# A change to a kernel

A Trainium2 kernel in Tile for eight cores. Each change is traced through the code before it is run; then its result is given, and at the end why.

## The inputs

From the reference program:

~~~python
kernel_name = 'mk_sandwich_d1_jaxref_r8_e17496'
~~~

The reference program's inputs, by name, type and shape, before any split over the cores:

~~~text
L0_attn_x: bfloat16 [8, 256, 128]
L0_attn_w_in: bfloat16 [384, 128]
L0_attn_b_in: bfloat16 [384]
L0_attn_w_out: bfloat16 [128, 128]
L0_attn_b_out: bfloat16 [128]
L0_ffn_centroid: bfloat16 [8, 128]
L0_ffn_Wg: bfloat16 [8, 128, 342]
L0_ffn_bg: bfloat16 [8, 342]
L0_ffn_W1: bfloat16 [8, 128, 342]
L0_ffn_b1: bfloat16 [8, 342]
L0_ffn_W2: bfloat16 [8, 342, 128]
L0_ffn_b2: bfloat16 [8, 128]
~~~

## The kernel

This version passes the check below.

~~~python
import concourse.bass as bass
from concourse import mybir
from concourse.masks import make_identity
F32 = mybir.dt.float32
BF16 = mybir.dt.bfloat16
ALU = mybir.AluOpType
ACT = mybir.ActivationFunctionType
B, L, D = 8, 256, 128
NE, H = 8, 342
NC3, HC = 3, 114
EPS = 1e-5
FILL_A, FILL_B = 12, 2
DVE_ACC = ((3, 1), (5, 1))
def input_shard_spec():
    return {"L0_attn_x": (("core_a", "core_b", "hbm"), None, None)}
def kernel(tc, ins, outs):
    nc = tc.nc
    out = outs[0]
    with (
        tc.sbuf_pool(name="const", bufs=1) as cp,
        tc.sbuf_pool(name="work", bufs=2) as wp,
        tc.psum_pool(name="pgu", bufs=6) as pgu,
        tc.psum_pool(name="py", bufs=2) as py,
    ):
        mine = cp.tile([128, 2, D], BF16, name="mine")
        every = cp.tile([128, B, 2 * D], BF16, name="every")
        with tc.manual_schedule():
            compute(tc, ins, cp, wp, pgu, py, mine)
        with tc.collective(replica_groups=[list(range(8))], shared_outs=[every[:]], sems=1) as coll:
            (recv,) = coll.sems
            coll.remote_dma_broadcast_einops(every[:], mine[:].rearrange("p j d -> p (j d)"), remote_sem=recv, repeat="R p f -> S p R f")
            coll.wait_inc(recv, 16, acquire=[every[:]])
        nc.sync.dma_start(out=out[:, :, :].rearrange("b (p j) d -> p b (j d)", j=2), in_=every[:])
def compute(tc, ins, cp, wp, pgu, py, mine):
    nc = tc.nc
    x_d = ins["L0_attn_x"]
    w_in, b_in = ins["L0_attn_w_in"], ins["L0_attn_b_in"]
    w_out, b_out = ins["L0_attn_w_out"], ins["L0_attn_b_out"]
    cen_d = ins["L0_ffn_centroid"]
    wg_d, bg_d = ins["L0_ffn_Wg"], ins["L0_ffn_bg"]
    w1_d, b1_d = ins["L0_ffn_W1"], ins["L0_ffn_b1"]
    w2_d, b2_d = ins["L0_ffn_W2"], ins["L0_ffn_b2"]
    V, S, P, G = nc.vector, nc.scalar, nc.tensor, nc.gpsimd
    RNG = range(2)
    def const(shape, dt, name):
        return cp.tile(shape, dt, name=name)
    x = const([128, 2, D], BF16, "x")
    wo = const([128, D], BF16, "wo")
    wv = const([128, D], BF16, "wv")
    bv = const([128, 1], BF16, "bv")
    bo = const([128, 1], BF16, "bo")
    wv_src = w_in[:, :].rearrange("(h s) i -> h s i", s=24)
    nc.sync.dma_start(out=x[:], in_=x_d[0].rearrange("(p j) d -> p j d", j=2))
    nc.sync.dma_start(out=wo[:], in_=w_out[:, :])
    nc.sync.dma_start(out=wv[:], in_=wv_src[:, 16:24, :])
    nc.sync.dma_start(out=bv[:], in_=b_in[:].rearrange("(h s) -> h s", s=24)[:, 16:24])
    nc.sync.dma_start(out=bo[:], in_=b_out[:].rearrange("(p o) -> p o", o=1))
    wg = const([128, NE, H], BF16, "wg")
    w1 = const([128, NE, H], BF16, "w1")
    w2 = const([HC + 1, NE, NC3, D], BF16, "w2")
    for e in range(0, NE, 2):
        nc.sync.dma_start(out=wg[:, e:e + 2, :], in_=wg_d[e:e + 2].rearrange("e d h -> d e h"))
        nc.sync.dma_start(out=w1[:, e:e + 2, :], in_=w1_d[e:e + 2].rearrange("e d h -> d e h"))
        nc.sync.dma_start(out=w2[:HC, e:e + 2], in_=w2_d[e:e + 2].rearrange("e (p c) d -> p e c d", c=NC3))
    idf = const([128, 128], F32, "idf")
    make_identity(nc, idf[:])
    cen = const([NE, D], BF16, "cen")
    bgn = const([NE, H], BF16, "bgn")
    b1n = const([NE, H], BF16, "b1n")
    G.dma_start(out=bgn[:], in_=bg_d[:, :])
    G.dma_start(out=b1n[:], in_=b1_d[:, :])
    G.dma_start(out=cen[:], in_=cen_d[:, :])
    G.dma_start(out=w2[HC:HC + 1, :, 0, :], in_=b2_d[:, :].rearrange("(o e) d -> o e d", o=1))
    iota_i = const([128, NE], mybir.dt.int32, "iota_i")
    G.iota(iota_i[:], [[1, NE]], base=0, channel_multiplier=0)
    half = const([128, 4], F32, "half")
    G.memset(half[:], 0.5)
    quart = const([128, 128], F32, "quart")
    G.memset(quart[:], 0.25)
    iota_f = const([128, NE], F32, "iota_f")
    G.tensor_copy(iota_f[:], iota_i[:])
    junk = const([128, 512], BF16, "junk")
    V.memset(junk[:], 0.0)
    eps = const([128, 1], F32, "eps")
    V.memset(eps[:], EPS)
    warm = const([128, 1], F32, "warm")
    S.activation(warm[:], eps[:], ACT.Sqrt)
    hb = [[const([HC + (c == 0), 2, D], BF16, f"hb{i}{c}") for c in range(NC3)] for i in RNG]
    for i in RNG:
        V.memset(hb[i][0][96:HC + 1], 1.0)
    cb = const([128, 128], BF16, "cb")
    V.tensor_scalar(cb[:], idf[:], 1.0 / D, None, ALU.subtract)
    idb = const([128, 128], BF16, "idb")
    V.tensor_copy(idb[:], idf[:])
    def bank():
        return pgu.tile([128, 512], F32, name="gu")
    p1, pq, pb, pz0, pz1, wps = [bank()[:, :D] for _ in range(5)] + [bank()]
    pz = [pz0, pz1]
    def fill(n, cols):
        for _ in range(n):
            P.matmul(wps[:, :cols], junk[:, :128], junk[:, :cols], start=True, stop=True)
    fill(4, 512)
    pxt = py.tile([128, 3, D], BF16, name="ye")
    xt = const([128, 2, D], BF16, "xt")
    xst = const([128, 2, 6], F32, "xst")
    mv1 = const([128, 2, 2], F32, "mv1")
    sd1 = const([128, 2], F32, "sd1")
    r1 = const([128, 2], F32, "r1")
    xc = const([128, 2, D], F32, "xc")
    for j in RNG:
        P.transpose(pxt[:, j, :], x[:, j, :], idb[:])
    for j in RNG:
        V.bn_stats(xst[:, j, :], x[:, j, :])
    P.matmul(p1, wo[:], cb[:], start=True, stop=True)
    p1h = const([128, D], BF16, "p1h")
    p1l = const([128, D], BF16, "p1l")
    S.copy(xt[:], pxt[:, 0:2, :])
    S.copy(p1h[:], p1)
    for j in RNG:
        V.bn_aggr(mv1[:, j, :], xst[:, j, :])
    V.tensor_tensor(p1l[:], p1, p1h[:], ALU.subtract)
    wsum = const([128, 1], F32, "wsum")
    wjunk = const([128, D], F32, "wjunk")
    S.activation(wjunk[:], wv[:], ACT.Copy, accum_out=wsum[:])
    S.activation(sd1[:], mv1[:, :, 1], ACT.Sqrt, bias=eps[:, 0:1])
    mh = const([128, 1], BF16, "mh")
    ml = const([128, 1], BF16, "ml")
    V.tensor_scalar(mh[:], wsum[:], -1.0 / D, None, ALU.mult)
    V.scalar_tensor_tensor(ml[:], wsum[:], -1.0 / D, mh[:], ALU.mult, ALU.subtract)
    def bcast(col):
        return col[:, 0:1].to_broadcast([128, 128])
    P.matmul(pq, wv[:], p1h[:], start=True, stop=False)
    P.matmul(pq, wv[:], p1l[:], start=False, stop=False)
    P.matmul(pq, bcast(mh), p1h[:], start=False, stop=False)
    P.matmul(pq, bcast(mh), p1l[:], start=False, stop=False)
    P.matmul(pq, bcast(ml), p1h[:], start=False, stop=True)
    V.reciprocal(r1[:], sd1[:])
    V.tensor_scalar(xc[:, 0, :], x[:, 0, :], mv1[:, 0, 0:1], None, ALU.subtract)
    qh = const([128, D], BF16, "qh")
    ql = const([128, D], BF16, "ql")
    S.copy(qh[:], pq)
    V.tensor_tensor(ql[:], pq, qh[:], ALU.subtract)
    P.matmul(pb, bcast(bv), p1h[:], start=True, stop=False)
    P.matmul(pb, bcast(bv), p1l[:], start=False, stop=False)
    P.matmul(pb, bcast(bo), cb[:], start=False, stop=True)
    bc = const([128, D], F32, "bc")
    S.copy(bc[:], pb)
    for j in RNG:
        P.matmul(pz[j], xt[:, j, :], qh[:], start=True, stop=False)
    for j in RNG:
        P.matmul(pz[j], xt[:, j, :], ql[:], start=False, stop=True)
    V.tensor_scalar(xc[:, 1, :], x[:, 1, :], mv1[:, 1, 0:1], None, ALU.subtract)
    y = const([128, 2, D], F32, "y")
    sq = const([128, 2, D], F32, "sq")
    v2 = const([128, 2], F32, "v2")
    e3 = const([128, 2], F32, "e3")
    sd2 = const([128, 2], F32, "sd2")
    r2 = const([128, 2], F32, "r2")
    x1 = const([128, 2, D], F32, "x1")
    w = const([128, 2, D], F32, "w")
    v3 = const([128, 2], F32, "v3")
    sd3 = const([128, 2], F32, "sd3")
    r3 = const([128, 2], F32, "r3")
    st = const([128, 2, 6], F32, "st")
    mv = const([128, 2, 2], F32, "mv")
    xs = const([128, 2, D], BF16, "xs")
    xl = const([128, 2, D], BF16, "xl")
    xsT = const([128, 2, D], BF16, "xsT")
    xlT = const([128, 2, D], BF16, "xlT")
    ct = const([128, NE], BF16, "ct")
    csq = const([128, NE], F32, "csq")
    bp = const([HC, 2, NC3, NE], F32, "bp")
    fill(FILL_A - 6, 256)
    P.transpose(pxt[:, 2, :NE], cen[:], idb[:NE, :NE])
    for k, bn in enumerate((bgn, b1n)):
        for c in range(NC3):
            o = NE * (1 + k * NC3 + c)
            P.transpose(pxt[:HC, 2, o:o + NE], bn[:, c::NC3], idb[:NE, :NE])
    fill(5, 256)
    for j in RNG:
        V.scalar_tensor_tensor(y[:, j, :], pz[j], r1[:, j:j + 1], bc[:], ALU.mult, ALU.add)
    S.activation(sq[:, 0, :], y[:, 0, :], ACT.Square, scale=D ** -0.5, accum_out=v2[:, 0:1])
    S.activation(sd2[:, 0:1], v2[:, 0:1], ACT.Sqrt, bias=eps[:, 0:1])
    V.bn_stats(st[:, 0, :], y[:, 1, :])
    V.bn_aggr(mv[:, 0, :], st[:, 0, :])
    S.activation(sd2[:, 1:2], mv[:, 0, 1:2], ACT.Sqrt, bias=eps[:, 0:1])
    V.scalar_tensor_tensor(w[:, 0, :], xc[:, 0, :], sd2[:, 0:1], y[:, 0, :], ALU.mult, ALU.add)
    V.tensor_scalar(e3[:, 0:1], v2[:, 0:1], EPS, EPS, ALU.add, ALU.mult)
    V.tensor_scalar(e3[:, 1:2], mv[:, 0, 1:2], EPS, EPS, ALU.add, ALU.mult)
    V.scalar_tensor_tensor(w[:, 1, :], xc[:, 1, :], sd2[:, 1:2], y[:, 1, :], ALU.mult, ALU.add)
    S.activation(sq[:, 0, :], w[:, 0, :], ACT.Square, scale=D ** -0.5, accum_out=v3[:, 0:1])
    S.activation(sd3[:, 0:1], v3[:, 0:1], ACT.Sqrt, bias=e3[:, 0:1])
    V.bn_stats(st[:, 1, :], w[:, 1, :])
    V.tensor_copy(bp[:].rearrange("p k c e -> p (k c e)"), pxt[:HC, 2, NE:7 * NE])
    V.bn_aggr(mv[:, 1, :], st[:, 1, :])
    S.activation(sd3[:, 1:2], mv[:, 1, 1:2], ACT.Sqrt, bias=e3[:, 1:2])
    tl = const([128, 1], F32, "tl")
    S.activation(tl[:], sd3[:, 1:2], ACT.Silu)
    pxs = py.tile([128, 4, D], BF16, name="ye")
    V.tensor_scalar(ct[:], pxt[:, 2, :NE], -2.0, None, ALU.mult)
    V.reciprocal(r2[:], sd2[:])
    for j in RNG:
        V.reciprocal(r3[:, j:j + 1], sd3[:, j:j + 1])
        V.tensor_scalar(xs[:, j, :], w[:, j, :], r3[:, j:j + 1], None, ALU.mult)
    P.transpose(pxs[:, 0, :], xs[:, 0, :], idb[:])
    fill(FILL_B, 128)
    P.transpose(pxs[:, 1, :], xs[:, 1, :], idb[:])
    fill(FILL_B, 128)
    V.tensor_copy(xsT[:], pxs[:, 0:2, :])
    for j in RNG:
        V.scalar_tensor_tensor(xl[:, j, :], w[:, j, :], r3[:, j:j + 1], xs[:, j, :], ALU.mult, ALU.subtract)
    rr = const([128, 2], F32, "rr")
    s2 = const([128, 2], F32, "s2")
    G.tensor_copy(v3[:, 1:2], mv[:, 1, 1:2])
    G.tensor_tensor(rr[:], r3[:], r3[:], ALU.mult)
    G.tensor_tensor(s2[:], v3[:], rr[:], ALU.mult)
    G.tensor_scalar(s2[:], s2[:], float(D), None, ALU.mult)
    G.tensor_tensor(csq[:], ct[:], ct[:], ALU.mult)
    for j in RNG:
        G.tensor_scalar(x1[:, j, :], w[:, j, :], r2[:, j:j + 1], mv1[:, j, 0:1], ALU.mult, ALU.add)
    xsTf = xsT[:].rearrange("p a b -> p (a b)")
    def gate_up(e):
        banks = [bank()[:HC] for _ in range(NC3)]
        for c in range(NC3):
            P.matmul(banks[c][:, :256], wg[:, e, c::NC3], xsTf, start=True, stop=True)
            P.matmul(banks[c][:, 256:], w1[:, e, c::NC3], xsTf, start=True, stop=True)
        return banks
    def glu(e, banks, between=None):
        hs = []
        for c in range(NC3):
            s = wp.tile([HC, 256], BF16, name=f"s{c}")
            S.activation(s[:], banks[c][:, :256], ACT.Silu, bias=bp[:, 0, c, e:e + 1])
            h = hb[e % 2][c]
            V.scalar_tensor_tensor(h[:HC].rearrange("p a b -> p (a b)"), banks[c][:, 256:], bp[:, 1, c, e:e + 1], s[:],
                                   ALU.add, ALU.mult)
            hs.append(h)
            if between:
                between(c)
        return hs
    def down(e, hs):
        ye = py.tile([128, 2, D], F32, name="ye")
        for j in RNG:
            for c in range(NC3):
                P.matmul(ye[:, j, :], hs[c][:, j, :], w2[:HC + (c == 0), e, c, :], start=(c == 0), stop=(c == NC3 - 1))
        return ye
    we = const([128, 2, NE], F32, "we")
    acc = [const([128, D], F32, f"acc{j}") for j in RNG]
    def gather(e, ye):
        for j in RNG:
            if e == NE - 1 or (e, j) in DVE_ACC:
                V.scalar_tensor_tensor(acc[j][:], ye[:, j, :], we[:, j, e:e + 1], acc[j][:], ALU.mult, ALU.add)
            elif e == 0:
                S.activation(acc[j][:], ye[:, j, :], ACT.Copy, scale=we[:, j, e:e + 1])
            else:
                t = wp.tile([128, D], F32, name=f"t{j}")
                S.activation(t[:], ye[:, j, :], ACT.Copy, scale=we[:, j, e:e + 1])
                G.tensor_tensor(acc[j][:], acc[j][:], t[:], ALU.add)
    g0 = gate_up(0)
    for j in RNG:
        P.transpose(pxs[:, 2 + j, :], xl[:, j, :], idb[:])
    V.tensor_copy(xlT[:], pxs[:, 2:4, :])
    prt = py.tile([128, 512], F32, name="ye")
    for j in RNG:
        pj = prt[:, 8 * j:8 * j + 8]
        P.matmul(pj, xsT[:, j, :], ct[:], start=True, stop=False)
        P.matmul(pj, quart[:], csq[:], start=False, stop=False)
        P.matmul(pj, xlT[:, j, :], ct[:], start=False, stop=True)
    g1 = gate_up(1)
    d2 = const([128, 2, NE], F32, "d2")
    top = const([128, 2, 8], F32, "top")
    idx = const([128, 2, 8], mybir.dt.uint32, "idx")
    idxf = const([128, 2, 2], F32, "idxf")
    dist = const([128, 2, 2], F32, "dist")
    df = const([128, 2], F32, "df")
    th = const([128, 2], F32, "th")
    w0 = const([128, 2], F32, "w0")
    msk = const([128, 2, 2, NE], F32, "msk")
    S16 = [128, 2, NE]
    def route_a(c):
        if c == 0:
            for j in RNG:
                V.tensor_scalar(d2[:, j, :], prt[:, j * 8:j * 8 + 8], s2[:, j:j + 1], 1e-12, ALU.add, ALU.max)
            for j in RNG:
                V.max(top[:, j, :], d2[:, j, :])
            for j in RNG:
                V.max_index(idx[:, j, :], top[:, j, :], d2[:, j, :])
            G.tensor_tensor(dist[:], top[:, :, 0:2], half[:].rearrange("p (a b) -> p a b", a=2), ALU.pow)
            G.tensor_tensor(df[:], dist[:, :, 0], dist[:, :, 1], ALU.subtract)
        elif c == 1:
            V.tensor_copy(idxf[:], idx[:, :, 0:2])
        else:
            for k in RNG:
                V.tensor_tensor(msk[:, k], iota_f[:].unsqueeze(1).to_broadcast(S16), idxf[:, :, k:k + 1].to_broadcast(S16), ALU.is_equal)
    def route_b(c):
        if c == 0:
            V.tensor_tensor(msk[:, 0], msk[:, 0], msk[:, 1], ALU.subtract)
            V.tensor_scalar(w0[:], th[:], 0.5, 0.5, ALU.mult, ALU.add)
        elif c == 1:
            V.tensor_tensor(we[:], msk[:, 0], w0[:].unsqueeze(2).to_broadcast(S16), ALU.mult)
        else:
            V.tensor_tensor(we[:], we[:], msk[:, 1], ALU.add)
    hs = glu(0, g0, route_a)
    ye_prev = None
    for e in range(NE):
        ye = down(e, hs)
        if e + 2 < NE:
            g2 = gate_up(e + 2)
        if e == 1:
            S.activation(th[:], df[:], ACT.Tanh, scale=0.5)
        if e + 1 < NE:
            hs = glu(e + 1, g1, route_b if e == 1 else None)
        g1 = g2
        if e > 0:
            gather(e - 1, ye_prev)
        ye_prev = ye
    tl2 = const([128, 1], F32, "tl2")
    S.activation(tl2[:], eps[:], ACT.Sqrt)
    gather(NE - 1, ye_prev)
    fst = const([128, 2, 6], F32, "fst")
    mv4 = const([128, 2, 2], F32, "mv4")
    sd4 = const([128, 2], F32, "sd4")
    r4 = const([128, 2], F32, "r4")
    ac = const([128, 2, D], F32, "ac")
    for j in RNG:
        V.bn_stats(fst[:, j, :], acc[j][:])
    for j in RNG:
        V.bn_aggr(mv4[:, j, :], fst[:, j, :])
        S.activation(sd4[:, j:j + 1], mv4[:, j, 1:2], ACT.Sqrt, bias=eps[:, 0:1])
    for j in RNG:
        V.tensor_scalar(ac[:, j, :], acc[j][:], mv4[:, j, 0:1], None, ALU.subtract)
    for j in RNG:
        V.reciprocal(r4[:, j:j + 1], sd4[:, j:j + 1])
    for j in RNG:
        V.scalar_tensor_tensor(mine[:, j, :], ac[:, j, :], r4[:, j:j + 1], x1[:, j, :], ALU.mult, ALU.add)
~~~

## The check

Each version is built for the chip and then run in the instruction-level simulator with its race detector on. The run must end, and the outputs must be finite and agree with the reference within bounds. A version can fail by a data race, a semaphore race, a deadlock, NaN or inf, wrong values, a read of memory that it has not written, or a refusal by the build. The simulator fills memory that was never written with NaN and refuses most reads of bytes that still belong to an earlier tile. Tile gives a tile its slot at its first write; tiles of one tag take their slots in the order in which the code first writes them, while other ready work may be reordered; a deadlock over slots is found when the kernel is built.

## Change 1, to the kernel above

~~~diff
--- before.py
+++ after.py
@@ -10,7 +10,7 @@
 NC3, HC = 3, 114
 EPS = 1e-5
 FILL_A, FILL_B = 12, 2
-DVE_ACC = ((3, 1), (5, 1))
+DVE_ACC = ((2, 1), (3, 1), (5, 1), (6, 1))
 def input_shard_spec():
     return {"L0_attn_x": (("core_a", "core_b", "hbm"), None, None)}
 def kernel(tc, ins, outs):
@@ -50,9 +50,9 @@
     bv = const([128, 1], BF16, "bv")
     bo = const([128, 1], BF16, "bo")
     wv_src = w_in[:, :].rearrange("(h s) i -> h s i", s=24)
-    nc.sync.dma_start(out=x[:], in_=x_d[0].rearrange("(p j) d -> p j d", j=2))
     nc.sync.dma_start(out=wo[:], in_=w_out[:, :])
     nc.sync.dma_start(out=wv[:], in_=wv_src[:, 16:24, :])
+    nc.sync.dma_start(out=x[:], in_=x_d[0].rearrange("(p j) d -> p j d", j=2))
     nc.sync.dma_start(out=bv[:], in_=b_in[:].rearrange("(h s) -> h s", s=24)[:, 16:24])
     nc.sync.dma_start(out=bo[:], in_=b_out[:].rearrange("(p o) -> p o", o=1))
     wg = const([128, NE, H], BF16, "wg")
@@ -94,12 +94,22 @@
     V.tensor_copy(idb[:], idf[:])
     def bank():
         return pgu.tile([128, 512], F32, name="gu")
-    p1, pq, pb, pz0, pz1, wps = [bank()[:, :D] for _ in range(5)] + [bank()]
+    banks0 = [bank() for _ in range(6)]
+    p1, pq, pb, pz0, pz1 = [t[:, :D] for t in banks0[:5]]
+    wps = banks0[5]
     pz = [pz0, pz1]
     def fill(n, cols):
         for _ in range(n):
             P.matmul(wps[:, :cols], junk[:, :128], junk[:, :cols], start=True, stop=True)
     fill(4, 512)
+    P.matmul(p1, wo[:], cb[:], start=True, stop=True)
+    p1h = const([128, D], BF16, "p1h")
+    p1l = const([128, D], BF16, "p1l")
+    S.copy(p1h[:], p1)
+    wsum = const([128, 1], F32, "wsum")
+    wjunk = const([128, D], F32, "wjunk")
+    S.activation(wjunk[:], wv[:], ACT.Copy, accum_out=wsum[:])
+    V.tensor_tensor(p1l[:], p1, p1h[:], ALU.subtract)
     pxt = py.tile([128, 3, D], BF16, name="ye")
     xt = const([128, 2, D], BF16, "xt")
     xst = const([128, 2, 6], F32, "xst")
@@ -107,39 +117,31 @@
     sd1 = const([128, 2], F32, "sd1")
     r1 = const([128, 2], F32, "r1")
     xc = const([128, 2, D], F32, "xc")
-    for j in RNG:
-        P.transpose(pxt[:, j, :], x[:, j, :], idb[:])
-    for j in RNG:
-        V.bn_stats(xst[:, j, :], x[:, j, :])
-    P.matmul(p1, wo[:], cb[:], start=True, stop=True)
-    p1h = const([128, D], BF16, "p1h")
-    p1l = const([128, D], BF16, "p1l")
-    S.copy(xt[:], pxt[:, 0:2, :])
-    S.copy(p1h[:], p1)
-    for j in RNG:
-        V.bn_aggr(mv1[:, j, :], xst[:, j, :])
-    V.tensor_tensor(p1l[:], p1, p1h[:], ALU.subtract)
-    wsum = const([128, 1], F32, "wsum")
-    wjunk = const([128, D], F32, "wjunk")
-    S.activation(wjunk[:], wv[:], ACT.Copy, accum_out=wsum[:])
-    S.activation(sd1[:], mv1[:, :, 1], ACT.Sqrt, bias=eps[:, 0:1])
     mh = const([128, 1], BF16, "mh")
     ml = const([128, 1], BF16, "ml")
     V.tensor_scalar(mh[:], wsum[:], -1.0 / D, None, ALU.mult)
+    V.bn_stats(xst[:, 0, :], x[:, 0, :])
     V.scalar_tensor_tensor(ml[:], wsum[:], -1.0 / D, mh[:], ALU.mult, ALU.subtract)
+    V.bn_stats(xst[:, 1, :], x[:, 1, :])
+    for j in RNG:
+        V.bn_aggr(mv1[:, j, :], xst[:, j, :])
     def bcast(col):
         return col[:, 0:1].to_broadcast([128, 128])
     P.matmul(pq, wv[:], p1h[:], start=True, stop=False)
+    for j in RNG:
+        P.transpose(pxt[:, j, :], x[:, j, :], idb[:])
+    S.copy(xt[:], pxt[:, 0:2, :])
     P.matmul(pq, wv[:], p1l[:], start=False, stop=False)
     P.matmul(pq, bcast(mh), p1h[:], start=False, stop=False)
     P.matmul(pq, bcast(mh), p1l[:], start=False, stop=False)
     P.matmul(pq, bcast(ml), p1h[:], start=False, stop=True)
-    V.reciprocal(r1[:], sd1[:])
-    V.tensor_scalar(xc[:, 0, :], x[:, 0, :], mv1[:, 0, 0:1], None, ALU.subtract)
     qh = const([128, D], BF16, "qh")
     ql = const([128, D], BF16, "ql")
     S.copy(qh[:], pq)
+    S.activation(sd1[:], mv1[:, :, 1], ACT.Sqrt, bias=eps[:, 0:1])
     V.tensor_tensor(ql[:], pq, qh[:], ALU.subtract)
+    V.reciprocal(r1[:], sd1[:])
+    V.tensor_scalar(xc[:, 0, :], x[:, 0, :], mv1[:, 0, 0:1], None, ALU.subtract)
     P.matmul(pb, bcast(bv), p1h[:], start=True, stop=False)
     P.matmul(pb, bcast(bv), p1l[:], start=False, stop=False)
     P.matmul(pb, bcast(bo), cb[:], start=False, stop=True)
@@ -164,12 +166,19 @@
     st = const([128, 2, 6], F32, "st")
     mv = const([128, 2, 2], F32, "mv")
     xs = const([128, 2, D], BF16, "xs")
-    xl = const([128, 2, D], BF16, "xl")
+    wh = const([128, 2, D], BF16, "wh")
+    wl = const([128, 2, D], BF16, "wl")
     xsT = const([128, 2, D], BF16, "xsT")
-    xlT = const([128, 2, D], BF16, "xlT")
+    wT = const([128, 4, D], BF16, "wT")
     ct = const([128, NE], BF16, "ct")
     csq = const([128, NE], F32, "csq")
     bp = const([HC, 2, NC3, NE], F32, "bp")
+    rr = const([128, 2], F32, "rr")
+    s2 = const([128, 2], F32, "s2")
+    pw = banks0[0][:, :256].bitcast(BF16)
+    prt = banks0[1][:, :16]
+    pc2 = banks0[2][:, :NE]
+    c2b = const([128, NE], F32, "c2b")
     fill(FILL_A - 6, 256)
     P.transpose(pxt[:, 2, :NE], cen[:], idb[:NE, :NE])
     for k, bn in enumerate((bgn, b1n)):
@@ -190,34 +199,37 @@
     V.scalar_tensor_tensor(w[:, 1, :], xc[:, 1, :], sd2[:, 1:2], y[:, 1, :], ALU.mult, ALU.add)
     S.activation(sq[:, 0, :], w[:, 0, :], ACT.Square, scale=D ** -0.5, accum_out=v3[:, 0:1])
     S.activation(sd3[:, 0:1], v3[:, 0:1], ACT.Sqrt, bias=e3[:, 0:1])
+    for j in RNG:
+        G.tensor_copy(wh[:, j, :], w[:, j, :])
+        G.tensor_tensor(wl[:, j, :], w[:, j, :], wh[:, j, :], ALU.subtract)
     V.bn_stats(st[:, 1, :], w[:, 1, :])
-    V.tensor_copy(bp[:].rearrange("p k c e -> p (k c e)"), pxt[:HC, 2, NE:7 * NE])
+    V.reciprocal(r3[:, 0:1], sd3[:, 0:1])
     V.bn_aggr(mv[:, 1, :], st[:, 1, :])
+    V.tensor_scalar(xs[:, 0, :], w[:, 0, :], r3[:, 0:1], None, ALU.mult)
     S.activation(sd3[:, 1:2], mv[:, 1, 1:2], ACT.Sqrt, bias=e3[:, 1:2])
     tl = const([128, 1], F32, "tl")
     S.activation(tl[:], sd3[:, 1:2], ACT.Silu)
-    pxs = py.tile([128, 4, D], BF16, name="ye")
     V.tensor_scalar(ct[:], pxt[:, 2, :NE], -2.0, None, ALU.mult)
+    V.tensor_tensor(csq[:], ct[:], ct[:], ALU.mult)
+    V.reciprocal(r3[:, 1:2], sd3[:, 1:2])
+    V.tensor_scalar(xs[:, 1, :], w[:, 1, :], r3[:, 1:2], None, ALU.mult)
+    V.tensor_copy(bp[:].rearrange("p k c e -> p (k c e)"), pxt[:HC, 2, NE:7 * NE])
+    pxs = py.tile([128, 2, D], BF16, name="ye")
+    for j in RNG:
+        P.transpose(pxs[:, j, :], xs[:, j, :], idb[:])
+        P.transpose(pw[:, 2 * j * D:(2 * j + 1) * D], wh[:, j, :], idb[:])
+        fill(FILL_B, 128)
+    for j in RNG:
+        P.transpose(pw[:, (2 * j + 1) * D:(2 * j + 2) * D], wl[:, j, :], idb[:])
+    P.matmul(pc2, quart[:], csq[:], start=True, stop=True)
+    V.tensor_copy(xsT[:], pxs[:])
+    V.tensor_copy(wT[:].rearrange("p a b -> p (a b)"), pw)
+    V.tensor_copy(c2b[:], pc2)
     V.reciprocal(r2[:], sd2[:])
-    for j in RNG:
-        V.reciprocal(r3[:, j:j + 1], sd3[:, j:j + 1])
-        V.tensor_scalar(xs[:, j, :], w[:, j, :], r3[:, j:j + 1], None, ALU.mult)
-    P.transpose(pxs[:, 0, :], xs[:, 0, :], idb[:])
-    fill(FILL_B, 128)
-    P.transpose(pxs[:, 1, :], xs[:, 1, :], idb[:])
-    fill(FILL_B, 128)
-    V.tensor_copy(xsT[:], pxs[:, 0:2, :])
-    for j in RNG:
-        V.scalar_tensor_tensor(xl[:, j, :], w[:, j, :], r3[:, j:j + 1], xs[:, j, :], ALU.mult, ALU.subtract)
-    rr = const([128, 2], F32, "rr")
-    s2 = const([128, 2], F32, "s2")
     G.tensor_copy(v3[:, 1:2], mv[:, 1, 1:2])
     G.tensor_tensor(rr[:], r3[:], r3[:], ALU.mult)
     G.tensor_tensor(s2[:], v3[:], rr[:], ALU.mult)
     G.tensor_scalar(s2[:], s2[:], float(D), None, ALU.mult)
-    G.tensor_tensor(csq[:], ct[:], ct[:], ALU.mult)
-    for j in RNG:
-        G.tensor_scalar(x1[:, j, :], w[:, j, :], r2[:, j:j + 1], mv1[:, j, 0:1], ALU.mult, ALU.add)
     xsTf = xsT[:].rearrange("p a b -> p (a b)")
     def gate_up(e):
         banks = [bank()[:HC] for _ in range(NC3)]
@@ -229,6 +241,8 @@
         hs = []
         for c in range(NC3):
             s = wp.tile([HC, 256], BF16, name=f"s{c}")
+            if e == 1 and c == 1:
+                S.activation(th[:], df[:], ACT.Tanh, scale=0.5)
             S.activation(s[:], banks[c][:, :256], ACT.Silu, bias=bp[:, 0, c, e:e + 1])
             h = hb[e % 2][c]
             V.scalar_tensor_tensor(h[:HC].rearrange("p a b -> p (a b)"), banks[c][:, 256:], bp[:, 1, c, e:e + 1], s[:],
@@ -257,16 +271,11 @@
                 G.tensor_tensor(acc[j][:], acc[j][:], t[:], ALU.add)
     g0 = gate_up(0)
     for j in RNG:
-        P.transpose(pxs[:, 2 + j, :], xl[:, j, :], idb[:])
-    V.tensor_copy(xlT[:], pxs[:, 2:4, :])
-    prt = py.tile([128, 512], F32, name="ye")
-    for j in RNG:
-        pj = prt[:, 8 * j:8 * j + 8]
-        P.matmul(pj, xsT[:, j, :], ct[:], start=True, stop=False)
-        P.matmul(pj, quart[:], csq[:], start=False, stop=False)
-        P.matmul(pj, xlT[:, j, :], ct[:], start=False, stop=True)
+        P.matmul(prt[:, 8 * j:8 * j + 8], wT[:, 2 * j, :], ct[:], start=True, stop=False)
+        P.matmul(prt[:, 8 * j:8 * j + 8], wT[:, 2 * j + 1, :], ct[:], start=False, stop=True)
     g1 = gate_up(1)
-    d2 = const([128, 2, NE], F32, "d2")
+    S16 = [128, 2, NE]
+    d2 = const(S16, F32, "d2")
     top = const([128, 2, 8], F32, "top")
     idx = const([128, 2, 8], mybir.dt.uint32, "idx")
     idxf = const([128, 2, 2], F32, "idxf")
@@ -275,29 +284,31 @@
     th = const([128, 2], F32, "th")
     w0 = const([128, 2], F32, "w0")
     msk = const([128, 2, 2, NE], F32, "msk")
-    S16 = [128, 2, NE]
+    for j in RNG:
+        V.scalar_tensor_tensor(d2[:, j, :], prt[:, 8 * j:8 * j + 8], r3[:, j:j + 1], c2b[:], ALU.mult, ALU.add)
+    for j in RNG:
+        V.tensor_scalar(d2[:, j, :], d2[:, j, :], s2[:, j:j + 1], 1e-12, ALU.add, ALU.max)
+    for j in RNG:
+        V.max(top[:, j, :], d2[:, j, :])
+    G.tensor_tensor(dist[:], top[:, :, 0:2], half[:].rearrange("p (a b) -> p a b", a=2), ALU.pow)
+    G.tensor_tensor(df[:], dist[:, :, 0], dist[:, :, 1], ALU.subtract)
+    for j in RNG:
+        G.tensor_scalar(x1[:, j, :], w[:, j, :], r2[:, j:j + 1], mv1[:, j, 0:1], ALU.mult, ALU.add)
     def route_a(c):
         if c == 0:
             for j in RNG:
-                V.tensor_scalar(d2[:, j, :], prt[:, j * 8:j * 8 + 8], s2[:, j:j + 1], 1e-12, ALU.add, ALU.max)
-            for j in RNG:
-                V.max(top[:, j, :], d2[:, j, :])
-            for j in RNG:
                 V.max_index(idx[:, j, :], top[:, j, :], d2[:, j, :])
-            G.tensor_tensor(dist[:], top[:, :, 0:2], half[:].rearrange("p (a b) -> p a b", a=2), ALU.pow)
-            G.tensor_tensor(df[:], dist[:, :, 0], dist[:, :, 1], ALU.subtract)
+            V.tensor_copy(idxf[:], idx[:, :, 0:2])
         elif c == 1:
-            V.tensor_copy(idxf[:], idx[:, :, 0:2])
-        else:
             for k in RNG:
                 V.tensor_tensor(msk[:, k], iota_f[:].unsqueeze(1).to_broadcast(S16), idxf[:, :, k:k + 1].to_broadcast(S16), ALU.is_equal)
+        else:
+            V.tensor_tensor(msk[:, 0], msk[:, 0], msk[:, 1], ALU.subtract)
     def route_b(c):
-        if c == 0:
-            V.tensor_tensor(msk[:, 0], msk[:, 0], msk[:, 1], ALU.subtract)
+        if c == 1:
             V.tensor_scalar(w0[:], th[:], 0.5, 0.5, ALU.mult, ALU.add)
-        elif c == 1:
+        elif c == 2:
             V.tensor_tensor(we[:], msk[:, 0], w0[:].unsqueeze(2).to_broadcast(S16), ALU.mult)
-        else:
             V.tensor_tensor(we[:], we[:], msk[:, 1], ALU.add)
     hs = glu(0, g0, route_a)
     ye_prev = None
@@ -305,10 +316,8 @@
         ye = down(e, hs)
         if e + 2 < NE:
             g2 = gate_up(e + 2)
-        if e == 1:
-            S.activation(th[:], df[:], ACT.Tanh, scale=0.5)
         if e + 1 < NE:
-            hs = glu(e + 1, g1, route_b if e == 1 else None)
+            hs = glu(e + 1, g1, route_b if e == 0 else None)
         g1 = g2
         if e > 0:
             gather(e - 1, ye_prev)
~~~

### Trace

1. Hunks in order.
 - `DVE_ACC` gains (2,1) and (6,1): those `acc[1]` updates move from S and G to V.
 - The x load moves behind wo and wv on the sync queue.
 - `banks0` keeps six whole tiles of tag "gu" under names.
 - The p1 matmul, p1h, p1l and wsum move before the x work; the pxt transposes move inside the open pq group; sd1, r1 and xc move later.
 - xl and xlT go; wh, wl (bf16 [128,2,128]), wT ([128,4,128]) and c2b arrive. pw, prt and pc2 are views of banks0[0], [1] and [2].
 - G writes wh and wl; csq moves to V; bp's copy moves later; pxs shrinks to [128,2,D].
 - Tanh moves into `glu(1)`. prt leaves the "ye" tag, and d2 and top leave `route_a`. `route_b` now runs in `glu(1)`.

2. Early reordering. `P.matmul(p1, wo[:], cb[:]...)` needs wo and cb; cb is written by V above it. p1h is written by `S.copy(p1h[:], p1)` before `V.tensor_tensor(p1l[:], p1, p1h[:], ...)`. wsum is written before mh, and mh before ml. xst[:,0] and xst[:,1] are both written before the `bn_aggr` loop, mv1 before sd1, sd1 before r1. All writers precede their readers under the same names.

3. Can transposes into pxt inside the open pq group spoil pq? Between `P.matmul(pq, wv[:], p1h[:], start=True, stop=False)` and the p1l matmul, PE writes pxt[:,0:2]. pxt belongs to pool py, pq to pool pgu, and the Trainium skill's PSUM page says a first_mm clears written bits only in the bank containing its output. Two live tiles are in separate banks, so pq's bits stay set and the later four matmuls add.

4. First writes of "gu". The four fills write wps first, then p1, pq, pb, pz0, pz1: six tiles in six slots, the same order as before. pw reuses p1's own tile, whose last earlier read is p1l; prt reuses pq's, last read by ql; pc2 reuses pb's, last read by bc. These are write-after-read pairs inside one tile, which Tile tracks and orders.

5. pw shape. `banks0[0][:, :256].bitcast(BF16)` is 1024 bytes, hence 512 bf16. For j=0, wh goes to 0:128 and wl to 128:256; for j=1, wh to 256:384 and wl to 384:512. wT flattened is also 512 wide, so wT block 2j is wh_j and block 2j+1 is wl_j. The transposes have bf16 input and output; runs start at multiples of 256 bytes and have even length, so every pair fills an aligned word. Each transpose clears only written bits, never data, so earlier blocks survive to the copy.

6. Does the routing arithmetic hold? Before: (xs+xl)·ct + c² + s2, with xs+xl close to w·r3. Now prt = (wh+wl)·ct, and `V.scalar_tensor_tensor(d2[:, j, :], prt[...], r3[:, j:j + 1], c2b[:], ALU.mult, ALU.add)` gives r3·prt + c2b. c2b is quart-transposed times csq, 0.25·Σ(2c)² = Σc², on all 128 rows. s2 and the 1e-12 floor follow in the next V line. The value matches, and the two-term bf16 split retains the previous precision. G writes wh and wl from SBUF w into SBUF, which it may do; c2b, r3 and s2 are written earlier.

7. prt groups. j=0 runs start then stop in columns 0:8, followed by j=1 in 8:16 of the same bank. The second start clears bits of an already closed group, so no partial sum is lost. V may be ready to read columns 0:8 while PE writes 8:16; Tile's bank tracking serializes accesses by two engines within one bank of a tensor.

8. Slots at `g0 = gate_up(0)`. Before it, pw ends with the wT copy, pc2 with the c2b copy, pz0 and pz1 with y, wps with the last fill. Five slots can be free and prt holds the sixth, because it is written after g0. g0 takes three from the free pool; nothing forces it to take prt's slot. Two remain.

9. Slots at `g1 = gate_up(1)`. It needs three and two are free. The third bank must get prt's slot, yet prt's last reader, the d2 line, is written after g1. Is this a cycle? PE ahead of g1's third bank: prt's four matmuls, needing only wT and ct. V's d2 STT needs prt, r3 and c2b. V's queue ahead of it holds the xsT, wT and c2b copies and r2, none needing g1. So V can read prt, the slot is released, and g1's third bank proceeds. PE's later work waits on V, but V does not wait on that work. With ready work on other engines allowed ahead of a blocked first write, no cycle closes; a strictly textual allocation would be the danger, and the printed lines do not show what `tc.manual_schedule()` imposes. The stated rule orders only first writes of one tag.

10. Loop slots. `gate_up(2)` takes g0's three after `glu(0)`, gate_up(3) takes g1's after `glu(1)`, and so on up to gate_up(7) after glu(5). Each release comes before in code order.

11. Tag "ye", two slots: pxt, pxs, ye0, ye1, and so on. pxt's last reads are ct and bp; pxs's is xsT. down(0) and down(1) get those two slots. down(2) needs ye0 gathered, which `gather(0)` does at the end of e=1. down(7) needs ye5, gathered at e=6. Nothing blocks.

12. Routing order. `route_a` 0: idx, idxf; 1: msk[0], msk[1]; 2: msk[0] −= msk[1]. In glu(1), at c=1, S writes th from df (G computed it before glu(0)); `between(1)` then reads th for w0; `between(2)` writes we. The loop passes `route_b if e == 0`, so it happens in glu(1), and gather(0), at e=1, reads we afterwards. th is bound before glu(0) runs, so the closure resolves.

13. `DVE_ACC`. acc[1]: e=0 S, e=1 G, e=2 and 3 V, e=4 G, e=5, 6 and 7 V. Each update after e=0 reads acc, so the chain is tracked across engines. V's form has one PSUM tensor (ye), which is legal. The new SBUF tiles add about 1.5 KiB per partition, so space is no concern.

14. Moved x1 on G reads w, r2 and mv1, all written above; its reader is the final mine line. bp is copied before the first Silu of glu(0). No stale or unwritten read appears.

15. Weighing: no certain fault appears in data, arithmetic or operands. The riskiest new access is g1's third bank taking prt's slot; the d2 `scalar_tensor_tensor`, independent of g1, releases it. A build-time slot deadlock is the only substantial alternative. The forecast is a pass.

Verdict before the run: it passes the check (chance of passing: 71 in 100).

### Result

The version passed the check.

## Why change 1 passed

A near version read memory that it had not written, or went out of bounds:

~~~text
concourse.bass_interp.WorkerFailure: Worker process crashed during simulation: 1 (exit code 1), 2 (exit code 1), 3 (exit code 1), 4 (exit code 1), 5 (exit code 1), 6 (exit code 1), 7 (exit code 1), 8 (exit code 1)
Worker 1 raised RuntimeError: Attempt to read data for sbuf tensor th_353 (id: 84) accessed memory that's uninitialized
(The other workers' errors are in this exception's `raised`, and on stderr.)
~~~

From that version to this one:

~~~diff
--- before.py
+++ after.py
@@ -306,7 +306,7 @@
             V.tensor_tensor(msk[:, 0], msk[:, 0], msk[:, 1], ALU.subtract)
     def route_b(c):
-        if c == 0:
+        if c == 1:
             V.tensor_scalar(w0[:], th[:], 0.5, 0.5, ALU.mult, ALU.add)
-        elif c == 1:
+        elif c == 2:
             V.tensor_tensor(we[:], msk[:, 0], w0[:].unsqueeze(2).to_broadcast(S16), ALU.mult)
             V.tensor_tensor(we[:], we[:], msk[:, 1], ALU.add)
~~~

The riskiest place is `th`. `glu` calls `between(c)` after bank c's Silu and the V line that writes `h`, and it issues `S.activation(th[:], df[:], ACT.Tanh, scale=0.5)` only when `e == 1 and c == 1`. In the loop `route_b if e == 0` goes to `glu(1)`. So `route_b(0)` precedes the Tanh in code order, and `route_b(1)` follows it.

The version holds because `if c == 1:` puts `V.tensor_scalar(w0[:], th[:], ...)` in that second call. `we` is then formed at c = 2, before `gather(0)` at e = 1 reads it.

The near version had `if c == 0:`. Its `w0` line therefore read `th` before any instruction written above it had filled the tile. The message, "th_353 ... accessed memory that's uninitialized", names that tile; the instruction is likely this one, since it is the only reader of `th` printed. The rule is the checker's, from the message: a read such as this one on V must follow a write of the same tile; Tile, for its part, orders a read after writes that the code places before it.

The kernel before the change issued its Tanh at `if e == 1`, ahead of the `glu(2)` that ran its `route_b`.

On a chip the near version would likely compute `w0` from old SBUF bytes (not run).

The trace in hindsight. The forecast was right. Step 12 decided it: `th` is written at c = 1, and `between(1)` reads it afterwards. Step 15 instead called the slot of `prt` the riskiest access. The near version shows that the order of `th` was the fragile one.

Step 13 is false in "about 1.5 KiB": wh 512, wl 512, wT 1024 and c2b 32 make 2,080 bytes per partition, or 1,056 net after xl and xlT (512 each) go.

Step 9 left open what `tc.manual_schedule()` imposes. The pass settles that the build found no slot cycle there: the third bank of `gate_up(1)` waits for the `d2` lines, which V can run without it.

To carry over. When a producer and its consumer callback move into one unrolled loop, write out the per-index order, with the callback after the body, and check that the callback's index is not below the producer's.
